# A change to a kernel

A Trainium2 kernel in raw Bass. Each change is traced through the code before it is run; then its result is given, and at the end why.

## The inputs

From the reference program:

~~~python
kernel_name = 'mk_early_fusion_d1_tok_img256_r4_0d6dc0'
~~~

The reference program's inputs, by name, type and shape:

~~~text
x: float32 [2, 64, 128, 64]
txt: float32 [2, 128, 64]
L0_tok_W: float32 [64, 1152]
L0_attn_W_qkv: float32 [64, 192]
L0_attn_b_qkv: float32 [192]
L0_attn_W_out: float32 [64, 64]
L0_attn_b_out: float32 [64]
L0_ffn_ln1_w: float32 [64]
L0_ffn_ln2_w: float32 [64]
L0_ffn_wq: float32 [64, 64]
L0_ffn_wk: float32 [32, 64]
L0_ffn_wv: float32 [32, 64]
L0_ffn_wo: float32 [64, 64]
L0_ffn_router_w: float32 [8, 64]
L0_ffn_w1: float32 [8, 170, 64]
L0_ffn_w2: float32 [8, 64, 170]
L0_ffn_w3: float32 [8, 170, 64]
~~~

## The kernel

This version passes the check below. Parts that the changes do not touch are left out, as marked.

~~~python
from contextlib import ExitStack
import concourse.bass as bass
from concourse import mybir
F32 = mybir.dt.float32
F32R = mybir.dt.float32r
BF16 = mybir.dt.bfloat16
U32 = mybir.dt.uint32
ALU = mybir.AluOpType
ACT = mybir.ActivationFunctionType
AX = mybir.AxisListType
P = 128
B, C, T, V = 2, 64, 128, 64
PATCH, STRIDE = 16, 8
NBLK = T // STRIDE + 1
NPATCH = T // STRIDE
NF = 2 * (PATCH // 2 + 1)
RUN = 4
TOK = V * NPATCH
TXT = 128
L = TOK + TXT
TILES = L // P
GT = 3
GROUPS = TILES // GT
NG = B * GROUPS
NT = B * TILES
GW = GT * P
NH, NKV, HD = 4, 2, 16
NE, HID = 8, 170
NCH = NE * HID
PAIRS = NE // 2
CUT = (0, 114, 226, 340)
CHUNKS = PAIRS * 3
HIDP = 114
WCOLS = 2 * NCH + NE
LN_SCALE = 2.0 ** 40
LN2_20 = 20 * 0.6931471805599453
NEG = -1e30
PRING = 4
HRING = 4
MLAG = 2
SKEW = 3
FOLD = P // NF
FOLDS = -(-C // FOLD)
SPLITS = 4
def chunk(c):
    return (c // 3) * 2 * HID + CUT[c % 3], CUT[c % 3 + 1] - CUT[c % 3]
def s1_units(tile):
    n = (tile % TILES + 1) * P
    return [(h, k, min(512, n - k), k + 512 >= n) for k in range(0, n, 512) for h in range(NH)]
def s1_chunks(tile):
    return -(-(tile % TILES + 1) * P // 512)
def wave(groups, stages, skew):
    items = []
    for s in range(len(stages) + skew * (len(groups) - 1)):
        items += [(stages[s - skew * i], n) for i, n in enumerate(groups) if 0 <= s - skew * i < len(stages)]
    return items
def merged(main, side):
    if not side:
        return list(main)
    order = [((i + 0.5) / len(main), 0, item) for i, item in enumerate(main)]
    order += [((i + 0.5) / len(side), 1, item) for i, item in enumerate(side)]
    return [item for _, _, item in sorted(order, key=lambda x: x[:2])]
def maxima_items(tiles):
    items, waiting = [], []
    for t in tiles:
        units = len(s1_units(t))
        for i in range(units):
            items.append(("max", t, i))
            if i == units // 2 and waiting:
                items.append(("max_row", waiting.pop()))
        waiting.append(t)
    return items + [("max_row", t) for t in waiting]
def attention_items(n, side):
    steps = GT * (n % GROUPS) + GT
    items = []
    for j in range(steps):
        items += [("score", n, j, h) for h in range(NH)]
        if j:
            items.insert(len(items) - 2, ("weigh", n, j - 1))
    items += [("weigh", n, steps - 1), ("y_copy", n), ("y_turn", n)]
    return merged(items, side)
STAGES_TOKENS = [f"tap{i}" for i in range(2 * RUN)] + ["tok_copy", "tok_turn", "tok_place"]
STAGES_A = ["a_stats", "a_rstd", "a_norm", "a_turn", "a_xT", "a_qkv", "a_square", "a_r", "a_s4", "a_rq", "a_q2", "a_kv", "a_end"]
STAGES_KV = ["kv_sum", "kv_rsqrt", "kv_scale", "kv_turn", "kv_T", "kv_out", "kv_end"]
STAGES_B = ["b_mix", "b_h1", "b_rr", "b_norm", "b_turn", "b_hT", "b_proj", "b_copy", "b_rope", "b_split"] + [
    f"b_{what}{r}" for r in range(GT) for what in ("qk", "put")]
STAGES_W = ["w_turn", "w_yT", "w_out", "w_x2", "w_rs", "w_norm", "w_ft", "w_fT", "w_route", "w_top", "w_exp", "w_weights"]
TAKES = {"tok_turn": {7: "tok_place"}, "a_turn": {6: "a_xT"}, "a_qkv": {6: "a_square", 7: "a_square"}, "a_kv": {6: "a_end", 7: "a_end"},
         "kv_turn": {6: "kv_T"}, "kv_out": {7: "kv_end"}, "b_mix": {7: "b_h1"}, "b_turn": {6: "b_hT"}, "b_proj": {7: "b_copy"},
         "b_qk0": {6: "b_put0", 7: "b_put0"}, "b_qk1": {6: "b_put1", 7: "b_put1"}, "b_qk2": {6: "b_put2", 7: "b_put2"},
         "w_turn": {6: "w_yT"}, "w_out": {7: "w_x2"}, "w_ft": {6: "w_fT"}, "w_route": {7: "w_top"},
         "max_row": {6: None}, "y_turn": {7: None}}
FREED_BY = {"a_square": "a_kv", "b_norm": "b_turn", "b_turn": "b_proj", "b_copy": "b_rope", "b_rope": "b_split", "b_split": "b_qk2",
            "w_turn": "w_out", "w_norm": "w_ft"}
def settled(items):
    chains = (STAGES_TOKENS, STAGES_A, STAGES_KV, STAGES_B, STAGES_W)
    chain_of = {k: chain for chain in chains for k in chain}
    done, holder, out = set(), {}, []
    def emit(item):
        if item in done:
            return
        kind, n = item[:2]
        chain = chain_of.get(kind, (kind,))
        i = chain.index(kind)
        if i:
            emit((chain[i - 1], n))
        if kind in FREED_BY and n >= 2:
            emit((FREED_BY[kind], n - 2))
        if kind == "b_qk0" and n:
            emit(("b_put2", n - 1))
        for bank in TAKES.get(kind, {}):
            if bank in holder:
                emit(holder[bank])
        for bank, reader in TAKES.get(kind, {}).items():
            holder.pop(bank, None)
            if reader:
                holder[bank] = (reader, n)
        done.add(item)
        out.append(item)
    for item in items:
        emit(item)
    return out
def plan():
    g = [list(range(GROUPS * b, GROUPS * b + GROUPS)) for b in range(B)]
    tiles = [list(range(GT * n, GT * n + GT)) for n in range(NG)]
    def batch(b, side_a=(), side_b=()):
        return merged(wave(g[b], STAGES_A, SKEW), side_a) + merged([(k, b) for k in STAGES_KV] + wave(g[b], STAGES_B, SKEW), side_b)
    order = [(k, 0) for k in STAGES_TOKENS] + batch(0, [(k, 1) for k in STAGES_TOKENS], [("split", i) for i in range(SPLITS + 1)])
    order += maxima_items(tiles[0])
    first = attention_items(0, maxima_items(tiles[1])) + attention_items(1, maxima_items(tiles[2])) + attention_items(2, [])
    order += merged(first, batch(1))
    order += maxima_items(tiles[3])
    order += attention_items(3, maxima_items(tiles[4])) + attention_items(4, maxima_items(tiles[5]))
    order += attention_items(5, wave(g[0], STAGES_W, SKEW))
    return settled(order + wave(g[1], STAGES_W, SKEW))
def build(nc, x, txt, w_tok, w_small, w_exp, w_2, dft, consts, out):
    with ExitStack() as ctx:
        def sb(name, shape, dt=F32):
            return ctx.enter_context(nc.sbuf_tensor(name, shape, dt))
        def sem(name):
            return ctx.enter_context(nc.semaphore(name))
        X = sb("X", [P, B, NBLK, RUN, V])
        early = sb("early", [P, 2 * NG * GW])
# ... lines 144 to 147 left out
        dft_sb = work[0:FOLD * NF, FOLDS * C:FOLDS * C + FOLD * PATCH]
        cut = lambda first, k, pat, **kw: work[:, first * GT * C:(first + 2 * k) * GT * C].rearrange(pat, s=2, c=C, **kw)
        SQ = cut(0, 1, "p (s t c) -> p s t c", t=GT)
        QK2 = cut(2, 2, "p (s t a c) -> p s t a c", t=GT, a=2)
        Q4 = cut(6, 1, "p (s t c) -> p s t c", t=GT)
        KK = cut(8, 2, "p (s t a c) -> p s t a c", t=GT, a=2)
        Q2 = cut(12, 1, "p (s t c) -> p s t c", t=GT)
        HN = cut(14, 1, "p (s t c) -> p s t c", t=GT)
        WH = sb("WH", [P, WCOLS], F32R)
        WL = sb("WL", [P, WCOLS], F32R)
        W2 = sb("W2", [HIDP, CHUNKS, P])
        G = sb("G", [P, 2, RUN, 64])
        cst = sb("cst", [P, 128 + 2 * TILES * HD + NE])
        ident = cst[:, 0:128]
        cos = cst[:, 128:128 + TILES * HD].rearrange("p (t e) -> p t e", e=HD)
        sin = cst[:, 128 + TILES * HD:128 + 2 * TILES * HD].rearrange("p (t e) -> p t e", e=HD)
        iota = cst[:, 128 + 2 * TILES * HD:128 + 2 * TILES * HD + NE]
        identb = sb("identb", [P, P], BF16)
        maskb = sb("maskb", [P, P], BF16)
        bias = sb("bias", [P, 5])
        b_eps5, b_eps6, b_zero, b_20, b_eps11 = (bias[:, i:i + 1] for i in range(5))
        small = sb("small", [C + 1, 578])
        Wqkv = small[:, 0:192]
        WvT, Wout, Wffn, WoT, ln1_sb = (small[0:C, a:b] for a, b in ((192, 257), (257, 321), (385, 513), (513, 577), (577, 578)))
        bout = small[:, 321:385]
        wmean = sb("wmean", [C + 1, 2])
        WVO = sb("WVO", [C + 1, C])
        KVS = sb("KVS", [C, B, C])
        KVST = sb("KVST", [C, B, C])
        KVO = sb("KVO", [C, B, C])
        st = sb("st", [P, NG, 64])
        kst = sb("kst", [C, B, 4])
        KVA = sb("KVA", [P, B, C + 1])
        BN = sb("BN", [P, NG, GT, 6])
        MV = sb("MV", [P, NG, GT, 2])
        H = sb("H", [P, NT, C])
        D = sb("D", [P, NT, C])
# ... lines 185 to 190 left out
        RT = sb("RT", [P, 2, 2, GT, 6, HD])
        HL = sb("HL", [P, 2, GT, 6, 4, HD], F32R)
        QT = sb("QT", [P, NH, NT * P], F32R)
        KT = sb("KT", [P, NKV, NT * P], F32R)
        VA = sb("VA", [P, NT, NKV, 32])
        MXC = sb("MXC", [P, NT, NH, 3])
        NM = sb("NM", [P, NT, NH])
        ML = sb("ML", [P, NT, NH, 2], F32R)
        Xf = X[:, :, :, :, :].rearrange("p b k r v -> p (b k r v)")
        WR = Xf[:, 0:WCOLS + 1]
        PR = Xf[:, 0:PRING * NH * GW].rearrange("p (s h q) -> p s h q", s=PRING, h=NH)
        yo = PRING * NH * GW
        YS = Xf[:, yo:yo + 2 * GW].rearrange("p (s q) -> p s q", s=2)
        YN = Xf[:, yo + 2 * GW:yo + 2 * GW + NT * C].rearrange("p (t h e) -> p t h e", h=NH, e=HD)
        FL = sb("FL", [P, 2, GT, 2, C], F32R)
        FT = sb("FT", [P, NG, GW], F32R)
        RL = sb("RL", [P, NT, NE])
        TOP = sb("TOP", [P, NT, NE])
        IDX = sb("IDX", [P, NT, NE], U32)
        IDF = sb("IDF", [P, NT, 2])
        WA = sb("WA", [P, NT, NE])
        WB = sb("WB", [P, NT, NE])
        SI = Xf[0:HIDP, 0:HRING * GW].rearrange("p (s q) -> p s q", s=HRING)
        HH = Xf[0:HIDP, HRING * GW:2 * HRING * GW].rearrange("p (s q) -> p s q", s=HRING)
        YW = Xf[:, 2 * HRING * GW:2 * HRING * GW + 3 * NE * C].rearrange("p (s e c) -> p s e c", s=3, e=NE)
        bank = [ctx.enter_context(nc.psum_tensor(f"bank{i}", [P, 512], F32)) for i in range(8)]
# ... lines 217 to 227 left out
        order = plan()
        def follow(stages):
            for kind, *args in order:
                if kind in stages:
                    stages[kind](*args)
        def linker(eng, chain):
            count = [0]
            def link(ins):
                count[0] += 1
                ins.then_inc(chain, 1)
                eng.wait_ge(chain, count[0])
            return link
        def bc(ap, shape):
            return ap.unsqueeze(len(ap.shape)).to_broadcast(shape)
        def tiles(n):
            return slice(GT * n, GT * n + GT)
        @block.sync
        def _(sp):
# ... lines 246 to 260 left out
            for n in range(NG):
                b, g = divmod(n, GROUPS)
                sp.wait_ge(z["m_tr"], GT * n + GT)
                sp.dma_start(out[b, GW * g:GW * g + GW, :].rearrange("(t p) c -> p t c", p=P), H[:, tiles(n), :]).then_inc(z["s_out"], 16)
            sp.wait_ge(z["s_out"], 16 * NG)
        @block.gpsimd
        def _(po):
# ... lines 268 to 282 left out
            po.wait_ge(z["c_ones"], 1)
            po.memset(QT[64:P, NH // 2:, :].bitcast(F32), 0.0).then_inc(z["w_rows"], 1)
            link(po.memset(KT[64:P, :, :].bitcast(F32), 0.0))
            po.memset(KT[64:66, :, :].bitcast(F32), 1.0).then_inc(z["w_ones"], 1)
            po.wait_ge(z["w_ones"], 1)
            def split(i):
                part = lambda w, k: w[:, WCOLS // SPLITS * k:WCOLS // SPLITS * (k + 1)]
                if i == 0:
                    po.wait_ge(z["s_wf"], 32)
                if i < SPLITS:
                    po.tensor_scalar(part(WR, i), part(WR, i), WR[:, WCOLS:WCOLS + 1], None, ALU.mult).then_inc(z["w_mul"], 1)
                if i:
                    po.wait_ge(z["w_hi"], i)
                    po.tensor_tensor(part(WL, i - 1), part(WR, i - 1), part(WH, i - 1), ALU.subtract).then_inc(z["w_split"], 1)
            def a_q4(n):
                q = QK2[:, n % 2, :, 0, :]
                po.wait_ge(z["a_sqr"], n + 1)
                if n >= 2:
                    po.wait_ge(z["a_n2"], n - 1)
                po.tensor_tensor(Q4[:, n % 2, :, :], q, q, ALU.mult).then_inc(z["a_q4"], 1)
            def a_k(n):
                r = st[:, n, 21:27].rearrange("p (t two) -> p t two", two=2)
                k = QK2[:, n % 2, :, 1, :]
                po.wait_ge(z["a_r"], n + 1)
                if n >= 2:
                    po.wait_ge(z["a_kv"], n - 1)
                link(po.tensor_tensor(KK[:, n % 2, :, 0, :], k, bc(r[:, :, 1], [P, GT, C]), ALU.mult))
                po.tensor_tensor(KK[:, n % 2, :, 1, :], KK[:, n % 2, :, 0, :], KK[:, n % 2, :, 0, :], ALU.mult).then_inc(z["a_kk"], 1)
# ... lines 311 to 323 left out
            def max_split(t, i):
                if i < len(s1_units(t)) - 1:
                    return
                po.wait_ge(z["s_nm"], t + 1)
                link(po.tensor_copy(ML[:, t, :, 0], NM[:, t, :]))
                po.tensor_tensor(ML[:, t, :, 1], NM[:, t, :], ML[:, t, :, 0], ALU.subtract).then_inc(z["s_ml"], 1)
            steps = [0]
            def causal(n, j, h):
                if h < NH - 1:
                    return
                steps[0] += 1
                if j >= GT * (n % GROUPS):
                    q0 = P * (j - GT * (n % GROUPS))
                    po.wait_ge(z["e_done"], NH * steps[0])
                    dia = PR[:, (steps[0] - 1) % PRING, :, q0:q0 + P]
                    po.affine_select(out=dia, in_=dia, compare_op=ALU.is_ge, fill=0.0, base=0,
                                     pattern=[[0, NH], [1, P]], channel_multiplier=-1).then_inc(z["m_done"], 1)
            def w_norm(n):
                po.wait_ge(z["w_ss"], n + 1)
                po.tensor_tensor(H[:, tiles(n), :], H[:, tiles(n), :], D[:, tiles(n), :], ALU.add).then_inc(z["w_h"], 1)
            follow({"split": split, "a_r": a_q4, "a_s4": a_k, "b_rope": b_rope, "max": max_split, "score": causal, "w_rs": w_norm})
            for n in range(NG):
# ... lines 346 to 355 left out
        def _(ac):
            link = linker(ac, z["ac_chain"])
            ac.dma_start(small[:, :], w_small).then_inc(z["s_wa"], 16)
            ac.dma_start(cst[:, :], consts).then_inc(z["s_cst"], 16)
            ac.dma_start(H[:, TILES - 1:NT:TILES, :], txt.rearrange("b p c -> p b c")).then_inc(z["s_txt"], 16)
            ac.wait_ge(z["c_bias"], 1)
            ac.preload_act_table_set("natural_log_exp_and_others")
            def rsqrt(dst, src, tmp, scale, eps):
                link(ac.activation(tmp, src, ACT.Ln, bias=eps, scale=scale))
                return ac.activation(dst, tmp, ACT.Exp, bias=b_zero, scale=-0.5)
            def rsqrt_tiny(dst, src, tmp, rows=P):
                link(ac.activation(tmp, src, ACT.Ln, bias=b_zero[0:rows], scale=LN_SCALE))
                return ac.activation(dst, tmp, ACT.Exp, bias=b_20[0:rows], scale=-0.5)
            def split(i):
                if i < SPLITS:
                    part = lambda w: w[:, WCOLS // SPLITS * i:WCOLS // SPLITS * (i + 1)]
                    ac.wait_ge(z["w_mul"], i + 1)
                    ac.activation(part(WH), part(WR), ACT.Copy).then_inc(z["w_hi"], 1)
            def tok_copy(b):
                ac.wait_ge(z["tok_done"], b + 1)
                for half in range(2):
                    rows = slice(C * half, C * half + C)
                    ac.activation(hfm[rows, :].rearrange("p (v k) -> p v k", k=NPATCH),
                                  bank[2][rows, :].rearrange("p (k v) -> p v k", k=NPATCH), ACT.Copy).then_inc(z["h_fm"], 1)
            def tok_place(b):
                ac.wait_ge(z["h_tp"], b + 1)
                ac.activation(H[:, TILES * b:TILES * b + 8, :].rearrange("p (h t) c -> p h t c", h=2),
                              bank[7][:, :].rearrange("p (t h c) -> p h t c", t=4, h=2), ACT.Copy).then_inc(z["h_copied"], 1)
            def a_stats(n):
                ac.wait_ge(z["a_var"], n + 1)
                rsqrt(st[:, n, 12:15], MV[:, n, :, 1], st[:, n, 9:12], 1.0, b_eps5).then_inc(z["a_rstd"], 1)
            def a_norm(n):
                ac.wait_ge(z["a_tp"], n + 1)
                ac.activation(xnT[0:C, n, :], bank[6][0:C, 0:GW], ACT.Copy).then_inc(z["a_xT"], 1)
            def a_qkv(n):
                if n == 0:
                    ac.wait_ge(z["c_ones"], 1)
                if n >= 2:
                    ac.wait_ge(z["a_q2n"], n - 1)
                    ac.wait_ge(z["a_kv"], n - 1)
                ac.wait_ge(z["a_qk"], n + 1)
                ac.activation(QK2[:, n % 2, :, :, :].rearrange("p t a c -> p (t a c)"), bank[7][:, 0:GT * P], ACT.Square).then_inc(z["a_sqr"], 1)
                ac.wait_ge(z["a_v"], n + 1)
                ac.activation(V1[:, n % 2, :, 0:C], bank[6][:, 0:GT * C].rearrange("p (t c) -> p t c", c=C), ACT.Copy).then_inc(z["a_vc"], 1)
            def a_sums(n):
                ac.wait_ge(z["a_n2"], n + 1)
                rsqrt_tiny(st[:, n, 33:36], st[:, n, 27:30], st[:, n, 30:33]).then_inc(z["a_rq"], 1)
            def a_kv(n):
                ac.wait_ge(z["a_q2tp"], n + 1)
                ac.activation(q2T[:, n, :], bank[6][0:C, 0:GW], ACT.Copy).then_inc(z["a_q2T"], 1)
            def kv(b):
                ac.wait_ge(z["p_c"], b + 1)
                rsqrt_tiny(kst[:, b, 2:3], kst[:, b, 0:1], kst[:, b, 1:2], C).then_inc(z["p_rc"], 1)
            def b_out(n):
                ac.wait_ge(z["b_var"], n + 1)
                rsqrt(st[:, n, 18:21], MV[:, n, :, 1], st[:, n, 15:18], 1 + 1e-6, b_eps11).then_inc(z["b_rr"], 1)
                rsqrt(st[:, n, 12:15], MV[:, n, :, 1], st[:, n, 9:12], 1.0, b_eps5).then_inc(z["b_rstd"], 1)
            def b_turn(n):
                ac.wait_ge(z["b_tp"], n + 1)
                ac.activation(hnT[:, n % 2, :], bank[6][0:C, 0:GW], ACT.Copy).then_inc(z["b_hT"], 1)
            def b_qkv(n):
                ac.wait_ge(z["b_q"], n + 1)
                if n >= 2:
                    ac.wait_ge(z["b_rt"], n - 1)
                q = bank[7][:, 0:GT * P].rearrange("p (t c) -> p t c", c=P)
                ac.activation(QKs[:, n % 2, :, :, :].rearrange("p t h e -> p t (h e)"), q[:, :, 0:96], ACT.Copy).then_inc(z["b_qkc"], 1)
                ac.activation(VA[:, tiles(n), :, 0:HD], q[:, :, 96:128].rearrange("p t (v e) -> p t v e", e=HD), ACT.Copy).then_inc(z["b_qkc"], 1)
            def b_put(t):
                ac.wait_ge(z["b_qt"], t + 1)
                ac.activation(QT[0:64, :, t * P:t * P + P], bank[6][0:64, :].rearrange("p (h q) -> p h q", h=NH), ACT.Copy).then_inc(z["b_qT"], 1)
            units = [0]
            def score(n, j, h):
                q0 = max(0, P * (j - GT * (n % GROUPS)))
                u = units[0]
# ... lines 430 to 436 left out
                ac.activation(PR[:, step % PRING, h, q0:GW], bank[2 + u % 3][:, q0:GW], ACT.Exp,
                              bias=b_zero, scale=HD ** -0.5).then_inc(z["e_done"], 1)
            def y_copy(n):
                ac.wait_ge(z["pv_done"], units[0] // NH)
                if n >= 2:
                    ac.wait_ge(z["y_tp"], n - 1)
                ac.activation(YS[:, n % 2, :], bank[5][:, 0:GW], ACT.Copy).then_inc(z["y_cp"], 1)
            def w_turn(n):
                ac.wait_ge(z["w_tp"], n + 1)
                ac.activation(yT[:, n % 2, :], bank[6][0:C, 0:GW], ACT.Copy).then_inc(z["w_yT"], 1)
            def w_out(n):
                ac.wait_ge(z["w_ss"], n + 1)
                rsqrt(st[:, n, 33:36], st[:, n, 27:30], st[:, n, 30:33], 1 / C, b_eps6).then_inc(z["w_rs"], 1)
            def w_split(n):
                ac.wait_ge(z["w_ft"], n + 1)
                ac.activation(FT[:, n, :], bank[6][:, 0:GW], ACT.Copy).then_inc(z["w_fT"], 1)
            def w_route(n):
                ac.wait_ge(z["w_lg"], n + 1)
                ac.activation(RL[:, tiles(n), :], RL[:, tiles(n), :], ACT.Exp, bias=b_zero).then_inc(z["w_e"], 1)
            follow({"split": split, "tok_copy": tok_copy, "tok_place": tok_place, "a_rstd": a_stats, "a_xT": a_norm, "a_square": a_qkv, "a_rq": a_sums,
                    "a_end": a_kv, "kv_rsqrt": kv, "b_rr": b_out, "b_hT": b_turn, "b_copy": b_qkv,
                    "b_put0": lambda n: b_put(GT * n), "b_put1": lambda n: b_put(GT * n + 1), "b_put2": lambda n: b_put(GT * n + 2),
                    "score": score, "y_copy": y_copy, "w_yT": w_turn, "w_rs": w_out, "w_fT": w_split, "w_exp": w_route})
            u = 0
            for n in range(NG):
# ... lines 462 to 464 left out
                    if u >= HRING:
                        ac.wait_ge(z["m_h"], u - HRING + 1)
                    ac.activation(SI[0:m, u % HRING, :], bank[u % 2][0:m, 0:GW], ACT.Silu, bias=b_zero[0:m]).then_inc(z["m_s"], 1)
                    u += 1
        @block.vector
        def _(ve):
            link = linker(ve, z["ve_chain"])
            ve.memset(QT[64:P, 0:NH // 2, :].bitcast(F32), 0.0).then_inc(z["w_rows"], 1)
            ve.memset(xnT[C:C + 1, :, :], 1.0)
            ve.wait_ge(z["g_ready"], 1)
            per = 4 * FOLD
            for h in range(2):
                for a in range(0, C, per):
                    k = min(per, C - a)
                    src = bank[2 + a // per][64 * h:64 * h + 64, 0:k * PATCH].rearrange("p (o j h r) -> p h j r o", o=k, j=2, h=2)[:, h]
                    ins = ve.tensor_copy(G[64 * h:64 * h + 64, :, :, a:a + k], src)
            ins.then_inc(z["g_done"], 1)
            ve.wait_ge(z["s_wa"], 16)
            qk = Wqkv[:, 0:P].rearrange("p (a c) -> p a c", a=2)
            link(ve.tensor_reduce(wmean[:, :], qk, AX.X, ALU.add))
            link(ve.tensor_scalar(wmean[:, :], wmean[:, :], -1 / C, None, ALU.mult))
            ve.tensor_tensor(qk, qk, bc(wmean[:, :], [C + 1, 2, C]), ALU.add)
            ve.tensor_scalar(Wffn[:, :], Wffn[:, :], ln1_sb[:, 0:1], None, ALU.mult).then_inc(z["w_small"], 1)
            ve.wait_ge(z["wvo_ready"], 1)
            ve.tensor_tensor(WVO[:, :], bank[6][0:C + 1, P:P + C], bout[:, :], ALU.add).then_inc(z["wvo_done"], 1)
            def stats(n, done):
                for r in range(GT):
                    ins = ve.bn_stats(BN[:, n, r, :], H[:, GT * n + r, :])
                link(ins)
                for r in range(GT):
                    ins = ve.bn_aggr(MV[:, n, r, :], BN[:, n, r, :])
                ins.then_inc(done, 1)
            def normalised(n, dst, rstd, done):
                for r in range(GT):
                    ins = ve.tensor_scalar(dst(r), H[:, GT * n + r, :], MV[:, n, r, 0:1], st[:, n, rstd + r:rstd + r + 1], ALU.subtract, ALU.mult)
                ins.then_inc(done, 1)
            def a_stats(n):
                ve.wait_ge(z["h_copied"], n // GROUPS + 1)
                if n % GROUPS == GROUPS - 1:
                    ve.wait_ge(z["s_txt"], 16)
                stats(n, z["a_var"])
            def a_norm(n):
                ve.wait_ge(z["a_rstd"], n + 1)
                normalised(n, lambda r: D[:, GT * n + r, :], 12, z["a_xn"])
            def a_r(n):
                r = st[:, n, 21:27]
                ve.wait_ge(z["a_sqr"], n + 1)
                link(ve.tensor_reduce(st[:, n, 15:21], QK2[:, n % 2, :, :, :].rearrange("p t a c -> p (t a) c"), AX.X, ALU.add))
                link(ve.tensor_scalar(r, st[:, n, 15:21], 1e-7, None, ALU.add))
                ve.reciprocal(r, r).then_inc(z["a_r"], 1)
            def a_s4(n):
                r = st[:, n, 21:27]
                ve.wait_ge(z["a_r"], n + 1)
                rq = r.rearrange("p (t two) -> p t two", two=2)[:, :, 0]
                ve.wait_ge(z["a_q4"], n + 1)
                link(ve.tensor_reduce(st[:, n, 27:30], Q4[:, n % 2, :, :], AX.X, ALU.add))
                link(ve.tensor_tensor(st[:, n, 27:30], st[:, n, 27:30], rq, ALU.mult))
                link(ve.tensor_tensor(st[:, n, 27:30], st[:, n, 27:30], rq, ALU.mult))
                ve.tensor_scalar(st[:, n, 27:30], st[:, n, 27:30], 1e-24, None, ALU.max).then_inc(z["a_n2"], 1)
            def a_q2(n):
                rq = st[:, n, 21:27].rearrange("p (t two) -> p t two", two=2)[:, :, 0]
                ve.wait_ge(z["a_rq"], n + 1)
                link(ve.tensor_tensor(st[:, n, 36:39], st[:, n, 33:36], rq, ALU.mult))
                if n >= 2:
                    ve.wait_ge(z["a_q2tp"], n - 1)
                for r in range(GT):
                    ins = ve.tensor_scalar(Q2[:, n % 2, r, :], QK2[:, n % 2, r, 0, :], st[:, n, 36 + r:37 + r], None, ALU.mult)
                ins.then_inc(z["a_q2n"], 1)
            def a_end(n):
                b, g = divmod(n, GROUPS)
                ve.wait_ge(z["a_kv"], n + 1)
                if g == 0:
                    ins = ve.tensor_copy(KVA[:, b, :], bank[7][:, 0:C + 1])
                else:
                    ve.wait_ge(z["a_kvs"], n)
                    ins = ve.tensor_tensor(KVA[:, b, :], KVA[:, b, :], bank[7][:, 0:C + 1], ALU.add)
                ins.then_inc(z["a_kvs"], 1)
            def kv_sum(b):
                ve.wait_ge(z["a_kvs"], GROUPS * (b + 1))
                ve.tensor_scalar(kst[:, b, 0:1], KVA[C:P, b, C:C + 1], 1e-24, None, ALU.max).then_inc(z["p_c"], 1)
            def kv_scale(b):
                ve.wait_ge(z["p_rc"], b + 1)
                ve.tensor_scalar(KVS[:, b, :], KVA[0:C, b, 0:C], kst[:, b, 2:3], L ** -0.5, ALU.mult, ALU.mult).then_inc(z["p_kvs"], 1)
            def kv_T(b):
                ve.wait_ge(z["p_tp"], b + 1)
                ve.tensor_copy(KVST[:, b, :], bank[6][0:C, 0:C]).then_inc(z["p_kvT"], 1)
            def kv_end(b):
                ve.wait_ge(z["p_kvo"], b + 1)
                ve.tensor_copy(KVO[:, b, :], bank[7][0:C, 0:C]).then_inc(z["p_kvoS"], 1)
            def b_out(n):
                ve.wait_ge(z["b_o"], n + 1)
                ve.tensor_tensor(H[:, tiles(n), :], H[:, tiles(n), :], bank[7][:, 0:GT * C].rearrange("p (t c) -> p t c", c=C), ALU.add).then_inc(z["b_h1"], 1)
                ve.wait_ge(z["b_h1"], n + 1)
                stats(n, z["b_var"])
            def b_norm(n):
                ve.wait_ge(z["b_rr"], n + 1)
                if n >= 2:
                    ve.wait_ge(z["b_tp"], n - 1)
                normalised(n, lambda r: HN[:, n % 2, r, :], 18, z["b_hn"])
                ve.wait_ge(z["b_rstd"], n + 1)
                normalised(n, lambda r: D[:, GT * n + r, :], 12, z["b_h2"])
            def b_split(n):
                s = n % 2
                ve.wait_ge(z["b_rt"], n + 1)
                if n >= 2:
                    ve.wait_ge(z["b_qt"], GT * (n - 1))
                link(ve.tensor_copy(HL[:, s, :, :, 0, :], RT[:, s, 0]))
                link(ve.tensor_tensor(HL[:, s, :, :, 1, :], RT[:, s, 0], HL[:, s, :, :, 0, :], ALU.subtract))
                for slot in range(2):
                    ve.tensor_copy(HL[:, s, :, 0:NH, 2 + slot, :], HL[:, s, :, 0:NH, 1 - slot, :])
                ve.tensor_copy(HL[:, s, :, NH:6, 2:4, :].rearrange("p t h a e -> p t h (a e)"),
                               HL[:, s, :, NH:6, 0:2, :].rearrange("p t h a e -> p t h (a e)")).then_inc(z["b_hl"], 1)
            def b_put(t):
                ve.wait_ge(z["b_qt"], t + 1)
                ve.tensor_copy(KT[0:64, :, t * P:t * P + P], bank[7][0:64, 0:NKV * P].rearrange("p (h q) -> p h q", h=NKV)).then_inc(z["b_kT"], 1)
            unit = [0]
            def row_max(t, i):
                h, k, w, _ = s1_units(t)[i]
                u = unit[0]
                unit[0] += 1
                ve.wait_ge(z["s_done"], u + 1)
                ve.tensor_reduce(MXC[:, t, h, k // 512:k // 512 + 1], bank[u % 2][:, 0:w], AX.X, ALU.max, negate=True).then_inc(z["s_max"], 1)
                if i == len(s1_units(t)) - 1:
                    ve.wait_ge(z["s_max"], unit[0])
                    ve.tensor_reduce(NM[:, t, :], MXC[:, t, :, 0:s1_chunks(t)], AX.X, ALU.min).then_inc(z["s_nm"], 1)
            def max_row(t):
                ve.wait_ge(z["s_mt"], t + 1)
                ve.tensor_copy(QT[64:66, :, t * P:t * P + P], bank[6][0:2, :].rearrange("p (h q) -> p h q", h=NH)).then_inc(z["s_mT"], 1)
            def y_turn(n):
                ve.wait_ge(z["y_tp"], n + 1)
                y = bank[7][:, 0:GT * P].rearrange("p (t h e) -> p t h e", t=GT, h=NH)
                rs = st[:, n, 40:52].rearrange("p (t h) -> p t h", t=GT)
                link(ve.reciprocal(rs, y[:, :, :, HD]))
                ve.tensor_tensor(YN[:, tiles(n), :, :], y[:, :, :, 0:HD], bc(rs, [P, GT, NH, HD]), ALU.mult).then_inc(z["y_n"], 1)
            def w_out(n):
                ve.wait_ge(z["w_o"], n + 1)
                link(ve.tensor_tensor(D[:, tiles(n), :], D[:, tiles(n), :], bank[7][:, 0:GT * C].rearrange("p (t c) -> p t c", c=C), ALU.add))
                for r in range(GT):
                    x2 = D[:, GT * n + r, :]
                    ins = ve.tensor_tensor_reduce(SQ[:, n % 2, r, :], x2, x2, 1.0, 0.0, ALU.mult, ALU.add, st[:, n, 27 + r:28 + r])
                ins.then_inc(z["w_ss"], 1)
            def w_norm(n):
# ... lines 607 to 614 left out
                link(ve.tensor_copy(FL[:, n % 2, :, 0, :], D[:, tiles(n), :]))
                ve.tensor_tensor(FL[:, n % 2, :, 1, :], D[:, tiles(n), :], FL[:, n % 2, :, 0, :], ALU.subtract).then_inc(z["w_fl"], 1)
            def w_route(n):
                t3 = tiles(n)
                ve.wait_ge(z["w_r"], n + 1)
                lg = bank[7][:, 0:GT * NE].rearrange("p (t e) -> p t e", e=NE)
                link(ve.tensor_reduce(st[:, n, 52:55], lg, AX.X, ALU.max, negate=True))
                ve.tensor_tensor(RL[:, t3, :], lg, bc(st[:, n, 52:55], [P, GT, NE]), ALU.add).then_inc(z["w_lg"], 1)
            def w_weights(n):
# ... lines 624 to 626 left out
                for t in range(GT * n, GT * n + GT):
                    ins = ve.max(TOP[:, t, :], RL[:, t, :])
                link(ins)
                for t in range(GT * n, GT * n + GT):
# ... lines 631 to 638 left out
                    ve.tensor_scalar(WA[:, t, :], iota, IDF[:, t, 0:1], TOP[:, t, 0:1], ALU.is_equal, ALU.mult)
                    ins = ve.tensor_scalar(WB[:, t, :], iota, IDF[:, t, 1:2], TOP[:, t, 1:2], ALU.is_equal, ALU.mult)
                link(ins)
                link(ve.tensor_tensor(WA[:, t3, :], WA[:, t3, :], WB[:, t3, :], ALU.add))
                ve.tensor_tensor(WA[:, t3, :], WA[:, t3, :], bc(st[:, n, 58:61], [P, GT, NE]), ALU.mult).then_inc(z["w_wt"], 1)
            follow({"a_stats": a_stats, "a_norm": a_norm, "a_r": a_r, "a_s4": a_s4, "a_q2": a_q2, "a_end": a_end,
                    "kv_sum": kv_sum, "kv_scale": kv_scale, "kv_T": kv_T, "kv_end": kv_end,
                    "b_h1": b_out, "b_norm": b_norm, "b_split": b_split,
                    "b_put0": lambda n: b_put(GT * n), "b_put1": lambda n: b_put(GT * n + 1), "b_put2": lambda n: b_put(GT * n + 2),
                    "max": row_max, "max_row": max_row, "y_turn": y_turn,
                    "w_x2": w_out, "w_norm": w_norm, "w_top": w_route, "w_weights": w_weights})
            ve.wait_ge(z["w_wt"], NG)
            def weighted(t):
                ve.wait_ge(z["m_y"], CHUNKS * (t // GT + 1))
                if t >= 3:
                    ve.wait_ge(z["m_tr"], t - 2)
                ve.tensor_tensor(YW[:, t % 3], bank[4 + t % 4][:, :].rearrange("p (e c) -> p e c", c=C), bc(WA[:, t, :], [P, NE, C]),
                                 ALU.mult).then_inc(z["m_yw"], 1)
            for u in range(NG * CHUNKS):
# ... lines 658 to 663 left out
                ve.tensor_tensor(HH[0:m, u % HRING, :], SI[0:m, u % HRING, :], bank[2 + u % 2][0:m, 0:GW], ALU.mult).then_inc(z["m_h"], 1)
                if n and MLAG <= c + 1 < MLAG + GT:
                    weighted(GT * (n - 1) + c + 1 - MLAG)
            for r in range(GT):
                weighted(GT * (NG - 1) + r)
        @block.tensor
        def _(pe):
# ... lines 671 to 677 left out
            pe.wait_ge(z["s_wa"], 16)
            pe.matmul(bank[6][0:C + 1, P:P + C], WvT[:, :], Wout[:, :], start=True, stop=True).then_inc(z["wvo_ready"], 1)
            pe.wait_ge(z["wvo_done"], 1)
            pe.wait_ge(z["s_cst"], 16)
            pe.wait_ge(z["g_done"], 1)
            reader = {}
            def take(i, read, count):
                if i in reader:
                    pe.wait_ge(*reader[i])
                reader[i] = (z[read], count)
                return bank[i]
# ... lines 689 to 699 left out
            def tok_turn(b):
                pe.wait_ge(z["h_fm"], 2 * b + 2)
                dst = take(7, "h_copied", b + 1)
                for t in range(4):
                    ins = pe.transpose(dst[:, P * t:P * t + P], hfm[:, P * t:P * t + P], ident)
                ins.then_inc(z["h_tp"], 1)
            def turn(dst, src, done):
                for r in range(GT):
                    ins = pe.transpose(dst[0:C, P * r:P * r + P], src(r), ident)
                ins.then_inc(z[done], 1)
            def a_norm(n):
                pe.wait_ge(z["a_xn"], n + 1)
                turn(take(6, "a_xT", n + 1), lambda r: D[:, GT * n + r, :], "a_tp")
            def a_qkv(n):
                if n == 0:
                    pe.wait_ge(z["w_small"], 1)
                pe.wait_ge(z["a_xT"], n + 1)
                dst = take(7, "a_sqr", n + 1)
                for r in range(GT):
                    ins = pe.matmul(dst[:, P * r:P * r + P], xnT[:, n, P * r:P * r + P], Wqkv[:, 0:P], start=True, stop=True)
                ins.then_inc(z["a_qk"], 1)
                dst = take(6, "a_vc", n + 1)
                for r in range(GT):
                    ins = pe.matmul(dst[:, C * r:C * r + C], xnT[:, n, P * r:P * r + P], Wqkv[:, P:192], start=True, stop=True)
                ins.then_inc(z["a_v"], 1)
            def a_kv(n):
# ... lines 726 to 734 left out
            def kv_turn(b):
                pe.wait_ge(z["p_kvs"], b + 1)
                pe.transpose(take(6, "p_kvT", b + 1)[0:C, 0:C], KVS[:, b, :], ident[0:C, 0:C]).then_inc(z["p_tp"], 1)
            def kv_out(b):
                pe.wait_ge(z["p_kvT"], b + 1)
                pe.matmul(take(7, "p_kvoS", b + 1)[0:C, 0:C], KVST[:, b, :], Wout[:, :], start=True, stop=True).then_inc(z["p_kvo"], 1)
            def b_out(n):
                pe.wait_ge(z["p_kvoS"], n // GROUPS + 1)
                pe.wait_ge(z["a_q2T"], n + 1)
                dst = take(7, "b_h1", n + 1)
                for r in range(GT):
                    o = dst[:, C * r:C * r + C]
                    pe.matmul(o, xnT[:, n, P * r:P * r + P], WVO[:, :], start=True, stop=False)
                    ins = pe.matmul(o, q2T[:, n, P * r:P * r + P], KVO[:, n // GROUPS, :], start=False, stop=True)
                ins.then_inc(z["b_o"], 1)
            def b_turn(n):
                pe.wait_ge(z["b_hn"], n + 1)
                turn(take(6, "b_hT", n + 1), lambda r: HN[:, n % 2, r, :], "b_tp")
            def b_qkv(n):
                pe.wait_ge(z["b_hT"], n + 1)
                dst = take(7, "b_qkc", 2 * n + 2)
                for r in range(GT):
                    ins = pe.matmul(dst[:, P * r:P * r + P], hnT[:, n % 2, P * r:P * r + P], Wffn[:, :], start=True, stop=True)
                ins.then_inc(z["b_q"], 1)
            def b_qk(t):
                pe.wait_ge(z["b_hl"], t // GT + 1)
                src = HL[:, t // GT % 2, t % GT].bitcast(F32).rearrange("p h a e -> p h (a e)")
                dst = take(6, "b_qT", t + 1)
                for h in range(NH):
                    pe.transpose(dst[0:64, P * h:P * h + P], src[:, h], ident)
                dst = take(7, "b_kT", t + 1)
                for h in range(NKV):
                    ins = pe.transpose(dst[0:64, P * h:P * h + P], src[:, NH + h], ident)
                ins.then_inc(z["b_qt"], 1)
            unit = [0]
            def row_max(t, i):
                b = t // TILES
                h, k, w, diag = s1_units(t)[i]
                u = unit[0]
                unit[0] += 1
                if u == 0:
                    pe.wait_ge(z["c_bf"], 2)
                    pe.wait_ge(z["w_ones"], 1)
                    pe.wait_ge(z["w_rows"], 2)
                if i == 0:
                    pe.wait_ge(z["b_qT"], t + 1)
                    pe.wait_ge(z["b_kT"], t + 1)
                if u >= 2:
                    pe.wait_ge(z["s_max"], u - 1)
                o = bank[u % 2]
                k0 = b * L + k
                ins = pe.matmul(o[:, 0:w], QT[:, h, t * P:t * P + P], KT[:, h // 2, k0:k0 + w], start=True, stop=not diag)
                if diag:
                    ins = pe.matmul(o[:, w - P:w], identb[:, :], maskb[:, :], start=False, stop=True)
                ins.then_inc(z["s_done"], 1)
            def max_row(t):
                pe.wait_ge(z["s_ml"], t + 1)
                dst = take(6, "s_mT", t + 1)
                for h in range(NH):
                    ins = pe.transpose(dst[0:2, P * h:P * h + P], ML[:, t, h, :].bitcast(F32), ident)
                ins.then_inc(z["s_mt"], 1)
            units = [0]
            steps = [0]
            diagonals = [0]
            def score(n, j, h):
                g = n % GROUPS
                q0 = max(0, P * (j - GT * g))
                key = (n // GROUPS) * L + P * j
                u = units[0]
                units[0] += 1
                if j == 0 and h == 0:
                    pe.wait_ge(z["s_mT"], GT * n + GT)
                if u >= 3:
                    pe.wait_ge(z["e_done"], u - 2)
                pe.matmul(bank[2 + u % 3][:, q0:GW], KT[:, h // 2, key:key + P], QT[:, h, GW * n + q0:GW * n + GW],
                          start=True, stop=True).then_inc(z["st_done"], 1)
            def weigh(n, j):
                g = n % GROUPS
                q0 = max(0, P * (j - GT * g))
                i = steps[0]
                steps[0] += 1
                if j == 0 and n:
                    pe.wait_ge(z["y_cp"], n)
                pe.wait_ge(z["e_done"], NH * (i + 1))
                if j >= GT * g:
                    diagonals[0] += 1
# ... lines 821 to 824 left out
                ins.then_inc(z["pv_done"], 1)
            def y_turn(n):
                pe.wait_ge(z["y_cp"], n + 1)
                dst = take(7, "y_n", n + 1)
                for r in range(GT):
                    ins = pe.transpose(dst[:, P * r:P * r + P], YS[:, n % 2, P * r:P * r + P], ident)
                ins.then_inc(z["y_tp"], 1)
            def w_turn(n):
                pe.wait_ge(z["y_n"], n + 1)
                turn(take(6, "w_yT", n + 1), lambda r: YN[:, GT * n + r, :, :].rearrange("p h e -> p (h e)"), "w_tp")
            def w_out(n):
                pe.wait_ge(z["w_yT"], n + 1)
                dst = take(7, "w_ss", n + 1)
                for r in range(GT):
                    ins = pe.matmul(dst[:, C * r:C * r + C], yT[:, n % 2, P * r:P * r + P], WoT[:, :], start=True, stop=True)
                ins.then_inc(z["w_o"], 1)
            def w_split(n):
                pe.wait_ge(z["w_fl"], n + 1)
                dst = take(6, "w_fT", n + 1)
                for r in range(GT):
                    src = FL[:, n % 2, r, :, :].bitcast(F32).rearrange("p a c -> p (a c)")
                    ins = pe.transpose(dst[:, P * r:P * r + P], src, ident)
                ins.then_inc(z["w_ft"], 1)
            def w_route(n):
                if n == 0:
                    pe.wait_ge(z["w_split"], SPLITS)
                pe.wait_ge(z["w_fT"], n + 1)
                dst = take(7, "w_lg", n + 1)
                for r in range(GT):
                    for w, first in ((WH, True), (WL, False)):
                        ins = pe.matmul(dst[:, NE * r:NE * r + NE], FT[:, n, P * r:P * r + P], w[:, 2 * NCH:WCOLS], start=first, stop=not first)
                ins.then_inc(z["w_r"], 1)
            def tap_of(i):
                return lambda b: tap(b, i)
            stages = {f"tap{i}": tap_of(i) for i in range(2 * RUN)}
            stages.update({"tok_turn": tok_turn, "a_turn": a_norm, "a_qkv": a_qkv, "a_kv": a_kv, "kv_turn": kv_turn, "kv_out": kv_out,
                           "b_mix": b_out, "b_turn": b_turn, "b_proj": b_qkv,
                           "b_qk0": lambda n: b_qk(GT * n), "b_qk1": lambda n: b_qk(GT * n + 1), "b_qk2": lambda n: b_qk(GT * n + 2),
                           "max": row_max, "max_row": max_row, "score": score, "weigh": weigh, "y_turn": y_turn,
                           "w_turn": w_turn, "w_out": w_out, "w_ft": w_split, "w_route": w_route})
            follow(stages)
            pe.wait_ge(z["s_w2"], 16)
            pe.wait_ge(z["w_lg"], NG)
            def hidden(n, c, u):
                c0, m = chunk(c)
                for k, (base, dst, sem_) in enumerate(((0, bank[u % 2], z["m_a"]), (NCH, bank[2 + u % 2], z["m_b"]))):
                    if u >= 2:
                        pe.wait_ge((z["m_s"], z["m_h"])[k], u - 1)
                    for w, first in ((WH, True), (WL, False)):
                        ins = pe.matmul(dst[0:m, 0:GW], w[:, base + c0:base + c0 + m], FT[:, n, :], start=first, stop=not first)
                    ins.then_inc(sem_, 1)
            def combine(n, c, u):
# ... lines 877 to 894 left out
def kernel(x, txt, L0_tok_W, L0_attn_W_qkv, L0_attn_b_qkv, L0_attn_W_out, L0_attn_b_out, L0_ffn_ln1_w, L0_ffn_ln2_w,
# ... lines 896 to 905 left out
    consts = np.concatenate([np.eye(P), table(np.cos(angle), np.cos(angle)), table(-np.sin(angle), np.sin(angle)),
                             np.tile(np.arange(NE), (P, 1))], axis=1)
# ... lines 908 to 922 left out
        first, end = CUT[i % 3], CUT[i % 3 + 1]
# ... lines 924 to 929 left out
    args = {n: nc.dram_tensor(f"in_{n}", a.shape, F32, kind="ExternalInput").ap() for n, a in arrays.items()}
    out = nc.dram_tensor("out_h", [B, L, C], F32, kind="ExternalOutput").ap()
# ... lines 932 to 935 left out
~~~

## The check

Each version is built for the chip and then run in the instruction-level simulator with its race detector on. The run must end, and the outputs must be finite and agree with the reference within bounds. A version can fail by a data race, a semaphore race, a deadlock, NaN or inf, wrong values, a read of memory that it has not written, or a refusal by the build. The simulator fills memory that was never written with NaN and refuses most reads of bytes that still belong to an earlier tile.

## Change 1, to the kernel above

~~~diff
--- before.py
+++ after.py
@@ -66,34 +66,42 @@
         units = len(s1_units(t))
         for i in range(units):
             items.append(("max", t, i))
-            if i == units // 2 and waiting:
-                items.append(("max_row", waiting.pop()))
-        waiting.append(t)
-    return items + [("max_row", t) for t in waiting]
-def attention_items(n, side):
-    steps = GT * (n % GROUPS) + GT
-    items = []
-    for j in range(steps):
-        items += [("score", n, j, h) for h in range(NH)]
-        if j:
-            items.insert(len(items) - 2, ("weigh", n, j - 1))
-    items += [("weigh", n, steps - 1), ("y_copy", n), ("y_turn", n)]
-    return merged(items, side)
+            if waiting and i in (1, 2):
+                items.append((("row_turn", "row_put")[i - 1], waiting[0]))
+        waiting = [t]
+    return items + [("row_turn", waiting[0]), ("row_put", waiting[0])]
+def attention_items(groups):
+    items, tail = [], []
+    for n in groups:
+        steps = GT * (n % GROUPS) + GT
+        for j in range(steps):
+            items += [("score", n, j, h) for h in range(NH)]
+            items[-2:-2] = [("weigh", n, j - 1)] if j else tail
+            if j == 1 and tail:
+                items.append(("y_turn", n - 1))
+        tail = [("weigh", n, steps - 1), ("y_copy", n)]
+    return items + tail + [("y_turn", groups[-1])]
+def spread(main, *sides):
+    order = [((i + 0.5), 0, item) for i, item in enumerate(main)]
+    for k, (first, last, items) in enumerate(sides):
+        order += [(first + (last - first) * (i + 0.5) / len(items), k + 1, item) for i, item in enumerate(items)]
+    return [item for _, _, item in sorted(order, key=lambda x: x[:2])]
 STAGES_TOKENS = [f"tap{i}" for i in range(2 * RUN)] + ["tok_copy", "tok_turn", "tok_place"]
 STAGES_A = ["a_stats", "a_rstd", "a_norm", "a_turn", "a_xT", "a_qkv", "a_square", "a_r", "a_s4", "a_rq", "a_q2", "a_kv", "a_end"]
 STAGES_KV = ["kv_sum", "kv_rsqrt", "kv_scale", "kv_turn", "kv_T", "kv_out", "kv_end"]
 STAGES_B = ["b_mix", "b_h1", "b_rr", "b_norm", "b_turn", "b_hT", "b_proj", "b_copy", "b_rope", "b_split"] + [
     f"b_{what}{r}" for r in range(GT) for what in ("qk", "put")]
+STAGES_ROW = ["row_turn", "row_put"]
 STAGES_W = ["w_turn", "w_yT", "w_out", "w_x2", "w_rs", "w_norm", "w_ft", "w_fT", "w_route", "w_top", "w_exp", "w_weights"]
 TAKES = {"tok_turn": {7: "tok_place"}, "a_turn": {6: "a_xT"}, "a_qkv": {6: "a_square", 7: "a_square"}, "a_kv": {6: "a_end", 7: "a_end"},
          "kv_turn": {6: "kv_T"}, "kv_out": {7: "kv_end"}, "b_mix": {7: "b_h1"}, "b_turn": {6: "b_hT"}, "b_proj": {7: "b_copy"},
          "b_qk0": {6: "b_put0", 7: "b_put0"}, "b_qk1": {6: "b_put1", 7: "b_put1"}, "b_qk2": {6: "b_put2", 7: "b_put2"},
          "w_turn": {6: "w_yT"}, "w_out": {7: "w_x2"}, "w_ft": {6: "w_fT"}, "w_route": {7: "w_top"},
-         "max_row": {6: None}, "y_turn": {7: None}}
+         "row_turn": {6: "row_put"}, "y_turn": {7: None}}
 FREED_BY = {"a_square": "a_kv", "b_norm": "b_turn", "b_turn": "b_proj", "b_copy": "b_rope", "b_rope": "b_split", "b_split": "b_qk2",
             "w_turn": "w_out", "w_norm": "w_ft"}
 def settled(items):
-    chains = (STAGES_TOKENS, STAGES_A, STAGES_KV, STAGES_B, STAGES_W)
+    chains = (STAGES_ROW, STAGES_TOKENS, STAGES_A, STAGES_KV, STAGES_B, STAGES_W)
     chain_of = {k: chain for chain in chains for k in chain}
     done, holder, out = set(), {}, []
     def emit(item):
@@ -127,11 +135,13 @@
         return merged(wave(g[b], STAGES_A, SKEW), side_a) + merged([(k, b) for k in STAGES_KV] + wave(g[b], STAGES_B, SKEW), side_b)
     order = [(k, 0) for k in STAGES_TOKENS] + batch(0, [(k, 1) for k in STAGES_TOKENS], [("split", i) for i in range(SPLITS + 1)])
     order += maxima_items(tiles[0])
-    first = attention_items(0, maxima_items(tiles[1])) + attention_items(1, maxima_items(tiles[2])) + attention_items(2, [])
-    order += merged(first, batch(1))
+    main = attention_items(g[0])
+    at = [main.index(("score", n, 0, 0)) for n in range(GROUPS)]
+    order += spread(main, (at[0], at[1] - 5, maxima_items(tiles[1])), (at[1] - 5, at[2] - 5, maxima_items(tiles[2])),
+                    (0, len(main), batch(1)))
     order += maxima_items(tiles[3])
-    order += attention_items(3, maxima_items(tiles[4])) + attention_items(4, maxima_items(tiles[5]))
-    order += attention_items(5, wave(g[0], STAGES_W, SKEW))
+    order += spread(attention_items(g[1]), (at[0], at[1] - 5, maxima_items(tiles[4])), (at[1] - 5, at[2] - 5, maxima_items(tiles[5])),
+                    (at[2], len(main), wave(g[0], STAGES_W, SKEW)))
     return settled(order + wave(g[1], STAGES_W, SKEW))
 def build(nc, x, txt, w_tok, w_small, w_exp, w_2, dft, consts, out):
     with ExitStack() as ctx:
@@ -162,6 +172,7 @@
         cos = cst[:, 128:128 + TILES * HD].rearrange("p (t e) -> p t e", e=HD)
         sin = cst[:, 128 + TILES * HD:128 + 2 * TILES * HD].rearrange("p (t e) -> p t e", e=HD)
         iota = cst[:, 128 + 2 * TILES * HD:128 + 2 * TILES * HD + NE]
+        identr = sb("identr", [P, P], F32R)
         identb = sb("identb", [P, P], BF16)
         maskb = sb("maskb", [P, P], BF16)
         bias = sb("bias", [P, 5])
@@ -471,6 +482,8 @@
             link = linker(ve, z["ve_chain"])
             ve.memset(QT[64:P, 0:NH // 2, :].bitcast(F32), 0.0).then_inc(z["w_rows"], 1)
             ve.memset(xnT[C:C + 1, :, :], 1.0)
+            ve.wait_ge(z["s_cst"], 16)
+            ve.tensor_copy(identr[:, :], ident)
             ve.wait_ge(z["g_ready"], 1)
             per = 4 * FOLD
             for h in range(2):
@@ -587,7 +600,7 @@
                 if i == len(s1_units(t)) - 1:
                     ve.wait_ge(z["s_max"], unit[0])
                     ve.tensor_reduce(NM[:, t, :], MXC[:, t, :, 0:s1_chunks(t)], AX.X, ALU.min).then_inc(z["s_nm"], 1)
-            def max_row(t):
+            def row_put(t):
                 ve.wait_ge(z["s_mt"], t + 1)
                 ve.tensor_copy(QT[64:66, :, t * P:t * P + P], bank[6][0:2, :].rearrange("p (h q) -> p h q", h=NH)).then_inc(z["s_mT"], 1)
             def y_turn(n):
@@ -645,7 +658,7 @@
                     "kv_sum": kv_sum, "kv_scale": kv_scale, "kv_T": kv_T, "kv_end": kv_end,
                     "b_h1": b_out, "b_norm": b_norm, "b_split": b_split,
                     "b_put0": lambda n: b_put(GT * n), "b_put1": lambda n: b_put(GT * n + 1), "b_put2": lambda n: b_put(GT * n + 2),
-                    "max": row_max, "max_row": max_row, "y_turn": y_turn,
+                    "max": row_max, "row_put": row_put, "y_turn": y_turn,
                     "w_x2": w_out, "w_norm": w_norm, "w_top": w_route, "w_weights": w_weights})
             ve.wait_ge(z["w_wt"], NG)
             def weighted(t):
@@ -707,6 +720,8 @@
                 for r in range(GT):
                     ins = pe.transpose(dst[0:C, P * r:P * r + P], src(r), ident)
                 ins.then_inc(z[done], 1)
+            def turn_split(dst, src):
+                return pe.matmul(dst, src, identr[:, :], start=True, stop=True)
             def a_norm(n):
                 pe.wait_ge(z["a_xn"], n + 1)
                 turn(take(6, "a_xT", n + 1), lambda r: D[:, GT * n + r, :], "a_tp")
@@ -758,13 +773,13 @@
                 ins.then_inc(z["b_q"], 1)
             def b_qk(t):
                 pe.wait_ge(z["b_hl"], t // GT + 1)
-                src = HL[:, t // GT % 2, t % GT].bitcast(F32).rearrange("p h a e -> p h (a e)")
+                src = HL[:, t // GT % 2, t % GT].rearrange("p h a e -> p h (a e)")
                 dst = take(6, "b_qT", t + 1)
                 for h in range(NH):
-                    pe.transpose(dst[0:64, P * h:P * h + P], src[:, h], ident)
+                    turn_split(dst[0:64, P * h:P * h + P], src[:, h])
                 dst = take(7, "b_kT", t + 1)
                 for h in range(NKV):
-                    ins = pe.transpose(dst[0:64, P * h:P * h + P], src[:, NH + h], ident)
+                    ins = turn_split(dst[0:64, P * h:P * h + P], src[:, NH + h])
                 ins.then_inc(z["b_qt"], 1)
             unit = [0]
             def row_max(t, i):
@@ -787,11 +802,11 @@
                 if diag:
                     ins = pe.matmul(o[:, w - P:w], identb[:, :], maskb[:, :], start=False, stop=True)
                 ins.then_inc(z["s_done"], 1)
-            def max_row(t):
+            def row_turn(t):
                 pe.wait_ge(z["s_ml"], t + 1)
                 dst = take(6, "s_mT", t + 1)
                 for h in range(NH):
-                    ins = pe.transpose(dst[0:2, P * h:P * h + P], ML[:, t, h, :].bitcast(F32), ident)
+                    ins = turn_split(dst[0:2, P * h:P * h + P], ML[:, t, h, :])
                 ins.then_inc(z["s_mt"], 1)
             units = [0]
             steps = [0]
@@ -842,8 +857,7 @@
                 pe.wait_ge(z["w_fl"], n + 1)
                 dst = take(6, "w_fT", n + 1)
                 for r in range(GT):
-                    src = FL[:, n % 2, r, :, :].bitcast(F32).rearrange("p a c -> p (a c)")
-                    ins = pe.transpose(dst[:, P * r:P * r + P], src, ident)
+                    ins = turn_split(dst[:, P * r:P * r + P], FL[:, n % 2, r, :, :].rearrange("p a c -> p (a c)"))
                 ins.then_inc(z["w_ft"], 1)
             def w_route(n):
                 if n == 0:
@@ -860,7 +874,7 @@
             stages.update({"tok_turn": tok_turn, "a_turn": a_norm, "a_qkv": a_qkv, "a_kv": a_kv, "kv_turn": kv_turn, "kv_out": kv_out,
                            "b_mix": b_out, "b_turn": b_turn, "b_proj": b_qkv,
                            "b_qk0": lambda n: b_qk(GT * n), "b_qk1": lambda n: b_qk(GT * n + 1), "b_qk2": lambda n: b_qk(GT * n + 2),
-                           "max": row_max, "max_row": max_row, "score": score, "weigh": weigh, "y_turn": y_turn,
+                           "max": row_max, "row_turn": row_turn, "score": score, "weigh": weigh, "y_turn": y_turn,
                            "w_turn": w_turn, "w_out": w_out, "w_ft": w_split, "w_route": w_route})
             follow(stages)
             pe.wait_ge(z["s_w2"], 16)
~~~

### Trace

1. The diff, in order.
 - `maxima_items`: one `max_row` item becomes `row_turn` (PE, bank 6) and `row_put` (VE), placed after units 1 and 2 of the next tile.
 - `attention_items(groups)`: chains three groups. The last `weigh` and `y_copy` move into the next group's step 0, and `y_turn` moves to the end of its step 1.
 - `spread` places side lists over index ranges of the main list.
 - `STAGES_ROW`, `TAKES` and `chains` gain the row pair.
 - `plan` uses `spread`.
 - `identr`, F32R [128,128], is new; VE waits `s_cst` and copies `ident` into it.
 - `turn_split` replaces `pe.transpose` in `b_qk`, `row_turn` and `w_split` with F32R matmuls. Banks 6 and 7 and the semaphores stay.

2. Sizes: L = 1024+128 = 1152, TILES = 9, GROUPS = 3, NG = 6, NT = 18. `s1_units` gives 4 units for tile%9 in 0..3, 8 for 4..7, and 12 for 8. So `i in (1, 2)` is reached for every tile, and no `row_turn` is dropped. For tiles[1] (3,4,5) there are 4+8+8 = 20 units plus 6 row items = 26. The last tile's pair comes from the `return` line.

3. Main list for groups 0,1,2. Group 0: 12 scores and 2 weighs, indices 0..13, with an empty tail. So at[1] = 14. Group 1: 24 scores, 5 weighs, 2 tail items and one `y_turn` = 32, so at[2] = 46. Group 2: 36+8+3 = 47, then 3 final items, so 96 in all. The conditional binds as `([weigh] if j else tail)`, and at j == 1 `tail` still names group n-1. Indices are the same for g[1].

4. Can `score(n,0,0)` come before its `row_put`? PE does `pe.wait_ge(z["s_mT"], GT * n + GT)`. Tiles[1] lies below position 9, while score(1,0,0) sits at 14.5. Tiles[2] lies between 9 and 41, while score(2,0,0) sits at 46.5. `settled` only pulls items earlier. Tiles[0] and tiles[3] are emitted whole before their attention. The order of t is kept, so `s_mT` counts line up and every engine's unit counter sees the same order.

5. Does `y_copy` wait for the right count now that it runs inside the next group? ACT does `ac.wait_ge(z["pv_done"], units[0] // NH)`. For y_copy(0), ACT has run 12 scores plus score(1,0,0) and score(1,0,1): 14 // 4 = 3, exactly group 0's three steps. For y_copy(1): (36+2)//4 = 9. For y_copy(2), at the end: 72//4 = 18. The insertion before the last two scores makes the floor correct.

6. Does that wait make a cycle? PE order is score(1,0,0), score(1,0,1), weigh(0,2), then score(1,0,2). weigh(0,2) waits `e_done` 12, met by ACT's earlier scores, and the diagonal fill on GpSimd waits `NH * steps[0]` = 12 too. Both precede in the common order. PE's weigh(1,0) comes before the last two scores of j = 1 and waits `y_cp` 1, from the y_copy already placed. Bank 5 is thus not overwritten before ACT reads it. The hidden lines of `score` and `weigh` cannot be inspected, but their item order for equal steps is unchanged.

7. YS slots: y_copy(2) overwrites slot 0 and waits `y_tp` 1, i.e. y_turn(0), placed at the end of step 1 of group 1. y_copy(3) waits y_tp 2 = y_turn(1), in group 2. y_copy(5) waits 4 = y_turn(3), in group 4. All are earlier items; weigh(3,0) waits `y_cp` 3, from the end of the first main list.

8. Bank 6 and 7 readers. Question: can PE hold at a `take` whose reader lies later in the order? `row_turn` records holder[6] = row_put; any later taker of 6 emits that row_put first. `row_turn` likewise emits, say, a_square when it finds a_qkv holding 6. a_square(n) in turn wants a_kv(n-2): wave position 11+3(n-2) = 3n+5, ahead of a_qkv(n) within that same stage step, so it is already done. y_turn pops bank 7 after its holder is emitted, and its own VE reader is the same item. b_copy(n) wants b_rope(n-2), which is earlier (8+3n-6 against 7+3n). The runtime `reader` map guards each reuse by `pe.wait_ge(*reader[i])`. No cycle appears.

9. Does `row_turn` see its data? It waits `s_ml` t+1, raised by GpSimd at the tile's last `max`, after VE's `s_nm`. VE's `row_put` waits `s_mt`. The zero rows of QT read by `row_max(t)` are read before `row_put(t)` writes them, through s_done, s_max, s_nm, s_ml, s_mt. Columns of other tiles are disjoint.

10. W side list for g[0]: 36 items over 46..96, after tiles[5] (below 41). Its inputs YN for n = 0..2 come from y_turns of the first main list. y_turn(4) at group 5's step 1 takes bank 7 among them, and `settled` emits w_x2 or w_top first. batch(1) spans 0..96 and ends before tiles[3].

11. `identr`: who writes it before the first read? VE waits `s_cst` 16, set by one ACT-queue DMA issued before any ACT wait, so no start-up cycle. The copy carries no increment. PE's first read is in b_qk(0), after `b_hl` 1 from a much later VE instruction. VectorE is a strict FIFO, and between the two lie VE instructions held by `link`'s completion waits; the Trainium skill's VectorE page warns that bare adjacency is no visibility fence, but these are not adjacent, and the PE wait is on a later completion. `row_turn` and `w_split` come later still through VE-derived chains. The neighbouring VE memsets touch other bytes.

12. Legality and value of the matmuls. `matmul(dst, src, identr)` gives src.T @ I. HL: src [128,64], out [64,128]. ML: [128,2], out [2,128]. FL: (a c) = 128, out [128,128]. Operands are all F32R, output is FP32 PSUM, and each lies within one bank (four times 128 = 512 columns). `start=True, stop=True` over disjoint columns accumulates nothing, so clearing bits for the bank costs no data. HL slots 0..3 are all written for all six heads, so no NaN multiplies a zero. Values were already written through F32R tiles, and one product by 1 plus zeros should return them. The consumers QT, KT and FT were F32R-fed before as well. The Trainium skill does not say how F32R rounds; the stored hi and lo halves being already in that form is what closes it.

13. Space: `identr` adds 512 bytes per partition. Printed buffers sum to about 204 thousand bytes of about 212,800 usable, and lines 144-147 and 185-190 hide others, so the total cannot be formed. This remains a small open risk.

14. Weighing. Counters, slots and bank handovers close on lines shown. The riskiest new access is PE's read of `identr`, closed by `pe.wait_ge(z["b_hl"], ...)` after the VE copy; the riskiest ordering is y_copy in the next group, closed by the floor of `units[0] // NH`. The residue is unseen space and F32R rounding. A pass is forecast.

Verdict before the run: it passes the check (chance of passing: 86 in 100).

### Result

The version passed the check.

## Why change 1 passed

A near version deadlocked:

~~~text
DeadlockException: Deadlock detected!
simulate(): machine quiescent with 14 timeline(s) still parked — deadlock:
  Core 0: PL waits for DVE, DVE waits for PE, PE waits for PL.
  Core 0: PL is stuck at I-192 (TensorCopy, kernel.py:342): s_nm (Sem170) is 6 and must be >= 7. DVE I-1772 (TensorReduce, kernel.py:605) would add 1, but comes 25 instructions after I-1726, where DVE is stuck; 11 more instructions would add to it.
  Core 0: DVE is stuck at I-1726 (TensorReduce, kernel.py:602): s_done (Sem168) is 37 and must be >= 38. PE I-3237 (Matmult, kernel.py:804) would add 1, 
~~~

From that version to this one:

~~~diff
--- before.py
+++ after.py
@@ -82,8 +82,8 @@
         tail = [("weigh", n, steps - 1), ("y_copy", n)]
     return items + tail + [("y_turn", groups[-1])]
-def spread(main, side, places):
-    first, last = places
-    order = [((i + 0.5) / len(main), 0, item) for i, item in enumerate(main)]
-    order += [(first + (last - first) * (i + 0.5) / len(side), 1, item) for i, item in enumerate(side)]
+def spread(main, *sides):
+    order = [((i + 0.5), 0, item) for i, item in enumerate(main)]
+    for k, (first, last, items) in enumerate(sides):
+        order += [(first + (last - first) * (i + 0.5) / len(items), k + 1, item) for i, item in enumerate(items)]
     return [item for _, _, item in sorted(order, key=lambda x: x[:2])]
 STAGES_TOKENS = [f"tap{i}" for i in range(2 * RUN)] + ["tok_copy", "tok_turn", "tok_place"]
@@ -136,14 +136,11 @@
     order = [(k, 0) for k in STAGES_TOKENS] + batch(0, [(k, 1) for k in STAGES_TOKENS], [("split", i) for i in range(SPLITS + 1)])
     order += maxima_items(tiles[0])
-    first = attention_items(g[0])
-    share = GT * NH / len(first) * 1.25
-    first = spread(first, maxima_items(tiles[1]), (0, share * 0.9))
-    first = spread(first, maxima_items(tiles[2]), (share, 3 * share * 0.9))
-    order += spread(first, batch(1), (0, 1))
+    main = attention_items(g[0])
+    at = [main.index(("score", n, 0, 0)) for n in range(GROUPS)]
+    order += spread(main, (at[0], at[1] - 5, maxima_items(tiles[1])), (at[1] - 5, at[2] - 5, maxima_items(tiles[2])),
+                    (0, len(main), batch(1)))
     order += maxima_items(tiles[3])
-    second = attention_items(g[1])
-    second = spread(second, maxima_items(tiles[4]), (0, share * 0.9))
-    second = spread(second, maxima_items(tiles[5]), (share, 3 * share * 0.9))
-    order += spread(second, wave(g[0], STAGES_W, SKEW), (0.5, 1))
+    order += spread(attention_items(g[1]), (at[0], at[1] - 5, maxima_items(tiles[4])), (at[1] - 5, at[2] - 5, maxima_items(tiles[5])),
+                    (at[2], len(main), wave(g[0], STAGES_W, SKEW)))
     return settled(order + wave(g[1], STAGES_W, SKEW))
 def build(nc, x, txt, w_tok, w_small, w_exp, w_2, dft, consts, out):
~~~

Tile order is the fragile point. `max_split(t, i)` waits `s_nm` for `t + 1`, and `row_turn(t)` waits `s_ml` for `t + 1`. Both counts name a tile only if tiles finish in ascending order. The rule comes from the code. Here tiles[1] ends below position 9 and tiles[2] starts there, via `(at[1] - 5, at[2] - 5, ...)`, both measured on the same 96-item main list.

The near version applied fractions to a list that had already grown. There `share` is 12/96*1.25 = 0.15625, so tiles[2] starts near 0.15625*122 = 19.06 in the 122-item list, while the tiles[1] items run to about index 39. Tile 6 therefore finishes before tile 5.

The message fits. `s_nm` is 6 (tiles 0 to 4, plus 6), and the GpSimd copy for tile 6 needs 7, which tile 5 must supply. PE likely stands at `row_turn(6)`, waiting `s_ml` for 7 (the message is cut before naming it). Units placed before it are 12+4+8+3+8+2 = 37, matching `s_done` 37. DVE needs 38, so tile 5's reduction never comes.

On a chip. No chip run of this version is shown, and a pass in the simulator leaves that open.

The trace in hindsight. The forecast was right. Step 4 decided it: with tiles[1] "below position 9" and tiles[2] "between 9 and 41", "The order of t is kept". It tied this to `s_mT` and did not name `s_nm` or `s_ml`, the counts that broke in the near version.

Step 13 is false: "about 204 thousand bytes" should be 192,764 for the printed buffers, `identr` included.

The pass settles for the simulator the doubts over space and over F32R rounding in step 12, which was an assumption. Step 6 left the hidden lines of `score` and `weigh` open; the run met no deadlock or race there.

To carry over. When a change interleaves work lists for several engines whose waits use an item's number as a count, place all lists on one unchanged scale and check that the numbered items still finish in ascending order.
